# Embedding lookups, pairwise dot products and a three-layer MLP

A Trainium2 kernel in raw Bass, and a series of changes to it. Each change is traced through the code, then its result is given.

The kernel processes eight chunks of 256 samples, each as two tiles of 128. Nineteen tables are gathered by indirect DMA and transposed on the tensor engine, while eight 1000-row tables are looked up by matmuls of `table_hi` and `table_lo` with one-hot units held in four `onehot` slots. The scalar and vector engines move the results from `p_et` into `et`, Gram matmuls give all pairwise products, and `samp`, `prod` and `zt` pick and transpose the wanted pairs for three MLP layers. Each chunk's queue also carries the prior chunk's MLP and the next chunk's one-hot units. Every engine has its own queue, and counted semaphores such as `oh_built`, `oh_used`, `et_moved`, `gram_moved` and `mlp_filled` order all reuse of buffers.

## The inputs

The reference program's inputs, by name, type and shape:

~~~text
dense_ctx: float32 [2048, 16]
ids: int32 [2048, 27]
tbl_0: float32 [1250, 128]
tbl_1: float32 [1250, 128]
tbl_2: float32 [125000, 128]
tbl_3: float32 [1000, 128]
tbl_4: float32 [1250, 128]
tbl_5: float32 [12500, 128]
tbl_6: float32 [12500, 128]
tbl_7: float32 [1250, 128]
tbl_8: float32 [12500, 128]
tbl_9: float32 [1250, 128]
tbl_10: float32 [12500, 128]
tbl_11: float32 [12500, 128]
tbl_12: float32 [1000, 128]
tbl_13: float32 [1000, 128]
tbl_14: float32 [1000, 128]
tbl_15: float32 [12500, 128]
tbl_16: float32 [1250, 128]
tbl_17: float32 [1250, 128]
tbl_18: float32 [1000, 128]
tbl_19: float32 [1000, 128]
tbl_20: float32 [1000, 128]
tbl_21: float32 [1000, 128]
tbl_22: float32 [12500, 128]
tbl_23: float32 [12500, 128]
tbl_24: float32 [1250, 128]
tbl_25: float32 [1250, 128]
tbl_26: float32 [1000, 128]
W_top1: float32 [367, 512]
b_top1: float32 [512]
W_top2: float32 [512, 256]
b_top2: float32 [256]
W_top3: float32 [256, 1]
~~~

## The kernel

This version passes the check below.

~~~python
import numpy as np
import concourse.bass as bass
from concourse import mybir
from contextlib import ExitStack
BATCH = 2048
EMB = 128
CTX = 16
TABLE_ROWS = [1250, 1250, 125000, 1000, 1250, 12500, 12500, 1250, 12500, 1250, 12500, 12500, 1000, 1000,
              1000, 12500, 1250, 1250, 1000, 1000, 1000, 1000, 12500, 12500, 1250, 1250, 1000]
FEATS = len(TABLE_ROWS)
H1, H2 = 512, 256
SMALL = 1000
NO = 8
ONEHOT_TABLES = [f for f in range(FEATS) if TABLE_ROWS[f] == SMALL][:NO]
GATHER_TABLES = [f for f in range(FEATS) if f not in ONEHOT_TABLES]
NG = FEATS - NO
SLOTS = GATHER_TABLES + ONEHOT_TABLES
KROWS = 125
KCH = SMALL // KROWS
TILE = 128
CHUNK = 2 * TILE
CHUNKS = BATCH // CHUNK
PAIR = 2
TILES = PAIR * CHUNK // TILE
RADIUS = (FEATS - 1) // 2
NB = 3
PAIRS = FEATS // NB * RADIUS
CTX_ROWS = 6
K1 = PAIRS + CTX_ROWS
def groups(total, count):
    sizes = [total // count + (g < total % count) for g in range(count)]
    return [(sum(sizes[:g]), sizes[g]) for g in range(count)]
GATHER_GROUPS = groups(NG, 5)
def pair_rows():
    iu = np.triu_indices(FEATS, k=1)
    row_of = {(a, b): k for k, (a, b) in enumerate(zip(*iu))}
    rows = np.full((NB, K1), -1)
    for b in range(NB):
        for q in range(PAIRS):
            n, r = b * (FEATS // NB) + q // RADIUS, 1 + q % RADIUS
            x, y = SLOTS[n], SLOTS[(n + r) % FEATS]
            rows[b, q] = row_of[(min(x, y), max(x, y))]
        for q in range(CTX_ROWS):
            if b * CTX_ROWS + q < CTX:
                rows[b, PAIRS + q] = len(iu[0]) + b * CTX_ROWS + q
    return rows
def build(nc, a):
    fp32, fp32r, i32 = mybir.dt.float32, mybir.dt.float32r, mybir.dt.int32
    ALU, ACT = mybir.AluOpType, mybir.ActivationFunctionType
    ctx = ExitStack()
    with ctx:
        def sb(name, shape, dt):
            return ctx.enter_context(nc.sbuf_tensor(name, shape, dt))
        def pb(name, shape, dt):
            return ctx.enter_context(nc.psum_tensor(name, shape, dt))
        def sem(name):
            return ctx.enter_context(nc.semaphore(name))
        def sems(name, n):
            return [sem(f"{name}{k}") for k in range(n)]
        SW = (FEATS + RADIUS) * 32
        OH_SLOTS = 4
        table_hi = sb("table_hi", [KROWS, NO, KCH * EMB], fp32r)
        table_lo = sb("table_lo", [KROWS, NO, KCH * EMB], fp32r)
        gath = sb("gath", [TILE, TILES, NG, EMB], fp32)
        et = sb("et", [EMB, 2, TILE * 32], fp32)
        onehot = sb("onehot", [KROWS, OH_SLOTS, 2, 2, CHUNK], fp32r)
        idx = sb("idx", [TILE, TILES, NG], i32)
        ids_bc = sb("ids_bc", [KROWS, NO, CHUNK], i32)
        gram = sb("gram", [128, 2, FEATS * 32], fp32)
        samp = sb("samp", [TILE, SW], fp32)
        prod = sb("prod", [TILE, 2, NB * PAIRS], fp32)
        zt = sb("zt", [K1, NB, CHUNK], fp32)
        zt_hi = sb("zt_hi", [K1, NB, CHUNK], fp32r)
        zt_lo = sb("zt_lo", [K1, NB, CHUNK], fp32r)
        h1 = sb("h1", [128, H1 // 128, CHUNK], fp32)
        h2 = sb("h2", [128, H2 // 128, CHUNK], fp32)
        y_sb = sb("y_sb", [1, 2, CHUNK], fp32)
        w1_hi = sb("w1_hi", [K1, NB, H1], fp32r)
        w1_lo = sb("w1_lo", [K1, NB, H1], fp32r)
        w2 = sb("w2", [128, H1 // 128, H2], fp32)
        w3 = sb("w3", [128, H2 // 128], fp32)
        b1 = sb("b1", [128, H1 // 128], fp32)
        b2 = sb("b2", [128, H2 // 128], fp32)
        ident = sb("ident", [128, 128], fp32)
        rowno = sb("rowno", [KROWS, KCH], fp32)
        late = gath[0:KROWS, 2:TILES, :, :].rearrange("p k s d -> p (k s d)")
        raw = [samp[0:KROWS, 0:KCH * EMB], gram[0:KROWS, :, :].rearrange("p k c -> p (k c)")[:, 0:KCH * EMB],
               h1[0:KROWS, :, :].rearrange("p m s -> p (m s)"), *(late[:, s * KCH * EMB:(s + 1) * KCH * EMB] for s in range(3))]
        RAWS = len(raw)
        w1_raw = gath[0:K1, 2:TILES, :, :].rearrange("p k s d -> p (k s d)")[:, 3 * KCH * EMB:3 * KCH * EMB + NB * H1]
        EB = 4
        p_et = [pb(f"p_et{s}", [128, 512], fp32) for s in range(EB)]
        p_gram = [pb(f"p_gram{s}", [128, 512], fp32) for s in range(2)]
        p_mlp = [pb(f"p_mlp{s}", [128, 512], fp32) for s in range(2)]
        idx_loaded = sems("idx_loaded", TILES)
        bc_loaded = sem("bc_loaded")
        bc_pair_loaded = sem("bc_pair_loaded")
        ctx_loaded = sem("ctx_loaded")
        raw_loaded = sems("raw_loaded", RAWS)
        rowno_loaded = sem("rowno_loaded")
        ident_loaded = sem("ident_loaded")
        w1_loaded = sem("w1_loaded")
        weights_loaded = sem("weights_loaded")
        gathered = [sems(f"gathered{k}_", len(GATHER_GROUPS)) for k in range(TILES)]
        out_stored = sems("out_stored", 2)
        tiles_begun = sem("tiles_begun")
        hi_made = sem("hi_made")
        lo_made = sem("lo_made")
        w1_hi_made = sem("w1_hi_made")
        w1_lo_made = sem("w1_lo_made")
        pad_zeroed = sem("pad_zeroed")
        oh_built = sems("oh_built", OH_SLOTS)
        oh_used = sems("oh_used", OH_SLOTS)
        chunk_built = sem("chunk_built")
        tile_transposed = sems("tile_transposed", TILES)
        et_filled = sem("et_filled")
        et_moved = sems("et_moved", 2)
        gram_filled = sems("gram_filled", 2)
        gram_moved = sems("gram_moved", 2)
        samp_ready = sem("samp_ready")
        prod_ready = sems("prod_ready", 2)
        mlp_filled = sems("mlp_filled", 2)
        zt_ready = sem("zt_ready")
        zt_hi_made = sem("zt_hi_made")
        zt_split = sem("zt_split")
        h1_ready = sem("h1_ready")
        h2_ready = sem("h2_ready")
        y_ready = sems("y_ready", 2)
        NWEIGHTS = 4
        UNITS = NO * 2 // OH_SLOTS
        GB = TILE // 16
        GRAMS = GB // 2
        MLP_USES = 3
        NTB = len(GATHER_GROUPS)
        assert NO == 2 * EB == 8 and NTB == EB + 1
        EVEN, ODD = (NTB + 1) // 2, NTB // 2
        def moves_before(c, engine):
            return 2 + c * (2 * (EVEN, ODD)[engine] + 2)
        def bank_of_table(t):
            return 2 * (t // 4) + t % 2, (t // 2) % 2
        def bank_of_tile(k, g):
            return p_et[g % EB if k == 0 else 2 + g % 2]
        def number(h, p):
            return PAIR * h + p
        def before(h, p):
            return (h, 0) if p else (h - 1, 1)
        def after(h, p):
            return (h + 1, 0) if p else (h, 1)
        def onehot_bank_ready(eng, h, p, bank):
            u = 2 * (bank // 2) + 1
            eng.wait_ge(oh_used[(4 * u + 3) % OH_SLOTS], UNITS * number(h, p) + (4 * u + 3) // OH_SLOTS + 1)
        def onehot_bank(bank):
            t = 4 * (bank // 2) + bank % 2
            return (et_slots(et, NG + t, 3, 0, 2)[:, ::2, :, :],
                    p_et[bank][:, :].rearrange("p (t k s) -> p t k s", t=2, k=2))
        def transposes_ready(eng, h, p, k, g):
            if g == NTB - 1:
                eng.wait_ge(tile_transposed[2 * p + k], h + 1)
            else:
                eng.wait_ge(et_filled, (NTB - 1) * (2 * number(h, p) + k) + g + 1)
        def transposed(k, g):
            s0, n = GATHER_GROUPS[g]
            return (et_slots(et, s0, n, k, 1),
                    bank_of_tile(k, g)[:, 0:n * TILE].rearrange("p (t k s) -> p t k s", t=n, k=1))
        block = ctx.enter_context(nc.Block())
        @block.sync
        def _(sp):
            def load_idx(h, p, k):
                tile = 2 * p + k
                sp.dma_start(idx[:, tile, :], a["ids_gather"][bass.ds(h * TILES + tile, 1), :, :].rearrange("o p f -> (o p) f")
                             ).then_inc(idx_loaded[tile], 16)
            def load_bc(h, p):
                sp.dma_start(ids_bc[:, :, :], a["ids_onehot"][bass.ds(number(h, p), 1), :, :].to_broadcast([KROWS, NO, CHUNK])
                             ).then_inc(bc_loaded, 16)
            def load_first_bc(t, n, loaded):
                sp.dma_start(ids_bc[:, t:t + n, :], a["ids_onehot"][0:1, t:t + n, :].to_broadcast([KROWS, n, CHUNK])).then_inc(loaded, 16)
            def load_ctx(h, p):
                sp.dma_start(zt[PAIRS:K1, :, :], a["ctx"][bass.ds(number(h, p), 1), :, :, :].rearrange("o q b s -> (o q) b s")
                             ).then_inc(ctx_loaded, 16)
            def load_raw(t):
                if t >= RAWS:
                    sp.wait_ge(lo_made, t - RAWS + 1)
                sp.dma_start(raw[t % RAWS], a["tables_onehot"][t]).then_inc(raw_loaded[t % RAWS], 16)
            def store_y(h, p):
                sp.wait_ge(y_ready[p], h + 1)
                sp.dma_start(a["out"][bass.ds(number(h, p), 1), :], y_sb[0:1, p, :]).then_inc(out_stored[p], 16)
            def during(h, p, idx_ahead, bc_ahead, first=False):
                if idx_ahead:
                    sp.wait_ge(tile_transposed[2 * p], h + 1)
                    load_idx(h + 1, p, 0)
                if not first:
                    sp.wait_ge(zt_split, number(h, p))
                    load_ctx(h, p)
                    store_y(*before(h, p))
                if idx_ahead:
                    sp.wait_ge(tile_transposed[2 * p + 1], h + 1)
                    load_idx(h + 1, p, 1)
                if bc_ahead:
                    sp.wait_ge(chunk_built, number(h, p) + 2)
                    load_bc(h + 1, p)
            for p in range(PAIR):
                sp.sem_inc(out_stored[p], 16)
            load_idx(0, 0, 0)
            load_raw(0)
            sp.dma_start(rowno[:, :], a["rowno"]).then_inc(rowno_loaded, 16)
            load_first_bc(0, 2, bc_pair_loaded)
            load_raw(1)
            load_raw(2)
            load_idx(0, 0, 1)
            load_raw(3)
            load_first_bc(2, NO - 2, bc_loaded)
            for t in range(4, RAWS):
                load_raw(t)
            sp.dma_start(w1_raw, a["w1"].rearrange("p b m -> p (b m)")).then_inc(w1_loaded, 16)
            for t in range(RAWS, NO):
                load_raw(t)
            for k in range(2):
                load_idx(0, 1, k)
            sp.wait_ge(chunk_built, 1)
            load_bc(0, 1)
            load_ctx(0, 0)
            during(0, 0, True, True, first=True)
            with sp.Fori(0, CHUNKS // PAIR - 2) as h:
                during(h, 1, True, True)
                during(h + 1, 0, True, True)
            during(CHUNKS // PAIR - 2, 1, True, True)
            during(CHUNKS // PAIR - 1, 0, False, False)
            during(CHUNKS // PAIR - 1, 1, False, False)
            store_y(CHUNKS // PAIR - 1, 1)
            for p in range(PAIR):
                sp.wait_ge(out_stored[p], 16 * (CHUNKS // PAIR + 1))
        @block.gpsimd
        def _(pool):
            def gather_tiles(h):
                for tile in range(TILES):
                    pool.wait_ge(idx_loaded[tile], 16 * (h + 1))
                    if not isinstance(h, int):
                        pool.wait_ge(tile_transposed[tile], h)
                    elif tile == 2:
                        pool.wait_ge(lo_made, NO)
                        pool.wait_ge(w1_lo_made, 1)
                    pool.sem_inc(tiles_begun, 1)
                    for g, (s0, n) in enumerate(GATHER_GROUPS):
                        for s in range(s0, s0 + n):
                            pool.indirect_dma_start(
                                gath[:, tile, s, :], None, a[f"tbl_{GATHER_TABLES[s]}"],
                                bass.IndirectOffsetOnAxis(ap=idx[:, tile, s:s + 1], axis=0),
                            ).then_inc(gathered[tile][g], 16)
            gather_tiles(0)
            with pool.Fori(1, CHUNKS // PAIR) as h:
                gather_tiles(h)
        @block.tensor
        def _(pe):
            def onehot_tables(h, p, u):
                c = number(h, p)
                if isinstance(c, int) and c == 0:
                    pe.wait_ge(lo_made, 2 * u + 2)
                elif u % 2 == 0:
                    pe.wait_ge(et_moved[0], moves_before(c - 1, 0) + EVEN * (1 + u // 2))
                    pe.wait_ge(et_moved[1], moves_before(c - 1, 1) + (1 if u == 0 else 2 * ODD))
                for part in range(4):
                    v = 4 * u + part
                    pe.wait_ge(oh_built[v % OH_SLOTS], UNITS * c + v // OH_SLOTS + 1)
                    for k in range(2):
                        kk = 2 * part + k
                        for t in (0, 1):
                            bank, half = bank_of_table(2 * u + t)
                            for tab in (table_hi, table_lo):
                                last = nc.tensor.matmul(p_et[bank][:, half * CHUNK:(half + 1) * CHUNK],
                                                        tab[:, 2 * u + t, kk * EMB:(kk + 1) * EMB], onehot[:, v % OH_SLOTS, k, t, :],
                                                        start=(kk == 0 and tab is table_hi), stop=(kk == KCH - 1 and tab is table_lo))
                    last.then_inc(oh_used[v % OH_SLOTS], 1)
            def transpose_batch(h, p, k, g):
                c, tile = number(h, p), 2 * p + k
                s0, n = GATHER_GROUPS[g]
                pe.wait_ge(gathered[tile][g], 16 * n * (h + 1))
                engine, n_moved = ((0, -1), (0, 0), (1, -1), (1, 0), (0, 1))[g] if k == 0 else ((0, 2), (1, 2), (0, 4), (1, 3), (0, 5))[g]
                pe.wait_ge(et_moved[engine], moves_before(c, engine) + n_moved)
                for s in range(s0, s0 + n):
                    last = nc.tensor.transpose(bank_of_tile(k, g)[:, (s - s0) * TILE:(s - s0 + 1) * TILE],
                                               gath[:, tile, s, :], ident[:, :])
                last.then_inc(tile_transposed[tile] if g == NTB - 1 else et_filled, 1)
            def gram_batch(h, p, k, b):
                c = number(h, p)
                if b == 0:
                    for engine in range(2):
                        pe.wait_ge(et_moved[engine], moves_before(c, engine) + (k + 1) * (EVEN, ODD)[engine])
                uses = GRAMS * (2 * c + k) + b // 2
                if not (isinstance(uses, int) and uses == 0):
                    pe.wait_ge(gram_moved[b % 2], uses)
                for q in range(4):
                    stat = et[:, k, 128 * (4 * b + q):128 * (4 * b + q + 1)]
                    mov = stat.rearrange("p (j f) -> p j f", f=32)[:, :, 0:FEATS]
                    last = nc.tensor.matmul(p_gram[b % 2][:, q * 4 * FEATS:(q + 1) * 4 * FEATS], stat, mov, start=True, stop=True)
                last.then_inc(gram_filled[b % 2], 1)
            def pairs(h, p, k):
                c = number(h, p)
                pe.wait_ge(prod_ready[k], c + 1)
                for b in range(NB):
                    last = nc.tensor.transpose(p_mlp[k][0:PAIRS, b * TILE:(b + 1) * TILE],
                                               prod[:, k, b * PAIRS:(b + 1) * PAIRS], ident[:, :])
                last.then_inc(mlp_filled[k], 1)
            def layer1(h, p):
                c = number(h, p)
                pe.wait_ge(zt_split, c + 1)
                for m in range(H1 // 128):
                    for b in range(NB):
                        for n, (w, z) in enumerate(((w1_hi, zt_hi), (w1_hi, zt_lo), (w1_lo, zt_hi))):
                            last = nc.tensor.matmul(p_mlp[m // 2][:, (m % 2) * CHUNK:(m % 2 + 1) * CHUNK],
                                                    w[:, b, m * 128:(m + 1) * 128], z[:, b, :],
                                                    start=(b == 0 and n == 0), stop=(b == NB - 1 and n == 2))
                    if m % 2 == 1:
                        last.then_inc(mlp_filled[m // 2], 1)
            def layer2(h, p):
                c = number(h, p)
                pe.wait_ge(h1_ready, H1 // 128 * (c + 1))
                for m in range(H2 // 128):
                    for k in range(H1 // 128):
                        last = nc.tensor.matmul(p_mlp[0][:, m * CHUNK:(m + 1) * CHUNK], w2[:, k, m * 128:(m + 1) * 128],
                                                h1[:, k, :], start=(k == 0), stop=(k == H1 // 128 - 1))
                last.then_inc(mlp_filled[0], 1)
            def layer3(h, p):
                c = number(h, p)
                pe.wait_ge(h2_ready, H2 // 128 * (c + 1))
                for k in range(H2 // 128):
                    last = nc.tensor.matmul(p_mlp[1][0:1, 0:CHUNK], w3[:, k:k + 1], h2[:, k, :],
                                            start=(k == 0), stop=(k == H2 // 128 - 1))
                last.then_inc(mlp_filled[1], 1)
            def chunk(h, p, first=False, final=False):
                prior, nxt = before(h, p), after(h, p)
                for g in range(NTB):
                    transpose_batch(h, p, 0, g)
                if not first:
                    pairs(*prior, 0)
                for b in range(GB):
                    gram_batch(h, p, 0, b)
                    if b == 1 and not first:
                        pairs(*prior, 1)
                    if b == 3 and not first:
                        layer1(*prior)
                    if b in (1, 5) and not final:
                        onehot_tables(*nxt, b // 4)
                    if b >= GB - NTB:
                        transpose_batch(h, p, 1, b - (GB - NTB))
                if not first:
                    layer2(*prior)
                for b in range(GB):
                    gram_batch(h, p, 1, b)
                    if b == 1 and not final:
                        onehot_tables(*nxt, 2)
                    if b == 3 and not first:
                        layer3(*prior)
                    if b == 5 and final:
                        pairs(h, p, 0)
                if not final:
                    onehot_tables(*nxt, 3)
            for u in range(NO // 2):
                onehot_tables(0, 0, u)
            pe.wait_ge(ident_loaded, 16)
            pe.wait_ge(pad_zeroed, 1)
            chunk(0, 0, first=True)
            pe.wait_ge(weights_loaded, 16 * NWEIGHTS)
            pe.wait_ge(w1_lo_made, 1)
            with pe.Fori(0, CHUNKS // PAIR - 1) as h:
                chunk(h, 1)
                chunk(h + 1, 0)
            end = (CHUNKS // PAIR - 1, 1)
            chunk(*end, final=True)
            pairs(*end, 1)
            layer1(*end)
            layer2(*end)
            layer3(*end)
        @block.scalar
        def _(act):
            act.dma_start(ident[:, :], a["ident"]).then_inc(ident_loaded, 16)
            def make_hi(t):
                act.wait_ge(raw_loaded[t % RAWS], 16 * (t // RAWS + 1))
                nc.scalar.copy(table_hi[:, t, :], raw[t % RAWS]).then_inc(hi_made, 1)
            def move_onehot(h, p, bank):
                onehot_bank_ready(act, h, p, bank)
                nc.scalar.copy(*onehot_bank(bank)).then_inc(et_moved[0], 1)
            def move_transposed(h, p, k, g):
                transposes_ready(act, h, p, k, g)
                nc.scalar.copy(*transposed(k, g)).then_inc(et_moved[0], 1)
            def move_gram(h, p, k, b):
                c = number(h, p)
                act.wait_ge(gram_filled[b % 2], GRAMS * (2 * c + k) + b // 2 + 1)
                for j in range(4):
                    src = p_gram[b % 2][32 * j:32 * j + 32, 0:16 * FEATS].rearrange("p (q c m) -> p q c m", q=4, c=4)[:, :, j, :]
                    dst = gram[32 * j:32 * j + 32, k, :].rearrange("p (m g) -> p g m", m=FEATS)[:, 4 * b:4 * b + 4, :]
                    last = nc.scalar.copy(dst, src)
                last.then_inc(gram_moved[b % 2], 1)
            def pick_pairs(h, p, k):
                act.wait_ge(samp_ready, 2 * number(h, p) + k + 1)
                nc.scalar.copy(prod[:, k, :].rearrange("p (n r) -> p n r", r=RADIUS), skewed(samp)).then_inc(prod_ready[k], 1)
            def make_zt_hi(h, p):
                c = number(h, p)
                act.wait_ge(ctx_loaded, 16 * (c + 1))
                act.wait_ge(zt_ready, 2 * (c + 1))
                nc.scalar.copy(zt_hi[:, :, :], zt[:, :, :]).then_inc(zt_hi_made, 1)
            def relu1(h, p):
                for m in range(H1 // 128):
                    if m % 2 == 0:
                        act.wait_ge(mlp_filled[m // 2], MLP_USES * number(h, p) + 2)
                    nc.scalar.activation(h1[:, m, :], p_mlp[m // 2][:, (m % 2) * CHUNK:(m % 2 + 1) * CHUNK],
                                         ACT.Relu, bias=b1[:, m:m + 1]).then_inc(h1_ready, 1)
            def relu2(h, p):
                act.wait_ge(mlp_filled[0], MLP_USES * number(h, p) + 3)
                for m in range(H2 // 128):
                    nc.scalar.activation(h2[:, m, :], p_mlp[0][:, m * CHUNK:(m + 1) * CHUNK],
                                         ACT.Relu, bias=b2[:, m:m + 1]).then_inc(h2_ready, 1)
            def chunk(h, p, first=False, final=False):
                prior = before(h, p)
                for g in range(0, NTB, 2):
                    move_transposed(h, p, 0, g)
                for b in range(GB):
                    move_gram(h, p, 0, b)
                    if b == 1 and not first:
                        make_zt_hi(*prior)
                    if b == 3 and not first:
                        relu1(*prior)
                    if b >= GB - NTB and (b - (GB - NTB)) % 2 == 0:
                        move_transposed(h, p, 1, b - (GB - NTB))
                pick_pairs(h, p, 0)
                if not first:
                    relu2(*prior)
                for b in range(GB):
                    move_gram(h, p, 1, b)
                if not final:
                    for bank in (0, 1):
                        move_onehot(*after(h, p), bank)
                pick_pairs(h, p, 1)
            for t in range(NO):
                make_hi(t)
                if t == 5:
                    act.wait_ge(w1_loaded, 16)
                    nc.scalar.copy(w1_hi[:, :, :].rearrange("p b m -> p (b m)"), w1_raw).then_inc(w1_hi_made, 1)
            for dst, src in ((w2, "w2"), (w3, "w3"), (b1, "b1"), (b2, "b2")):
                act.dma_start(dst[:], a[src]).then_inc(weights_loaded, 16)
            for bank in (0, 1):
                move_onehot(0, 0, bank)
            chunk(0, 0, first=True)
            act.wait_ge(weights_loaded, 16 * NWEIGHTS)
            with act.Fori(0, CHUNKS // PAIR - 1) as h:
                chunk(h, 1)
                chunk(h + 1, 0)
            end = (CHUNKS // PAIR - 1, 1)
            chunk(*end, final=True)
            make_zt_hi(*end)
            relu1(*end)
            relu2(*end)
        @block.vector
        def _(dve):
            nc.vector.memset(et[:, :, :].rearrange("p k (s f) -> p (k s) f", f=32)[:, :, FEATS:32], 0.0).then_inc(pad_zeroed, 1)
            dve.wait_ge(rowno_loaded, 16)
            def make_lo(t):
                dve.wait_ge(hi_made, t + 1)
                nc.vector.tensor_tensor(table_lo[:, t, :], raw[t % RAWS], table_hi[:, t, :].bitcast(fp32),
                                        ALU.subtract).then_inc(lo_made, 1)
            def build_onehot(h, p, v):
                c, t, s = number(h, p), 2 * (v // 4), v % OH_SLOTS
                if isinstance(c, int) and c == 0:
                    if v == 0:
                        dve.wait_ge(bc_pair_loaded, 16)
                    elif v == 4:
                        dve.wait_ge(bc_loaded, 16)
                elif v == 0:
                    dve.wait_ge(bc_loaded, 16 * (c + 1))
                uses = UNITS * c + v // OH_SLOTS
                if not (isinstance(uses, int) and uses == 0):
                    dve.wait_ge(oh_used[s], uses)
                kk = 2 * (v % 4)
                shape = [KROWS, 2, 2, CHUNK]
                nc.vector.tensor_tensor(onehot[:, s, :, :, :], ids_bc[:, t:t + 2, :].unsqueeze(1).to_broadcast(shape),
                                        rowno[:, kk:kk + 2].unsqueeze(2).unsqueeze(3).to_broadcast(shape), ALU.is_equal).then_inc(oh_built[s], 1)
                if v == 2 * NO - 1:
                    dve.drain().then_inc(chunk_built, 1)
            def move_onehot(h, p, bank):
                onehot_bank_ready(dve, h, p, bank)
                nc.vector.tensor_copy(*onehot_bank(bank)).then_inc(et_moved[1], 1)
            def move_transposed(h, p, k, g):
                transposes_ready(dve, h, p, k, g)
                nc.vector.tensor_copy(*transposed(k, g)).then_inc(et_moved[1], 1)
            def turn_gram(h, p, k):
                c = number(h, p)
                if not (isinstance(c, int) and c == 0 and k == 0):
                    bh, bp = (h, p) if k == 1 else before(h, p)
                    dve.wait_ge(prod_ready[1 - k], number(bh, bp) + 1)
                for s in range(2):
                    dve.wait_ge(gram_moved[s], GRAMS * (2 * c + k + 1))
                nc.vector.transpose(samp[:, 0:FEATS * 32], gram[:, k, :])
                nc.vector.transpose(samp[:, FEATS * 32:SW], gram[:, k, 0:RADIUS * 32]).then_inc(samp_ready, 1)
            def move_pairs(h, p, k):
                dve.wait_ge(mlp_filled[k], MLP_USES * number(h, p) + 1)
                nc.vector.tensor_copy(zt[0:PAIRS, :, k * TILE:(k + 1) * TILE],
                                      p_mlp[k][0:PAIRS, 0:NB * TILE].rearrange("p (b s) -> p b s", b=NB)).then_inc(zt_ready, 1)
            def make_zt_lo(h, p):
                dve.wait_ge(zt_hi_made, number(h, p) + 1)
                nc.vector.tensor_tensor(zt_lo[:, :, :], zt[:, :, :], zt_hi[:, :, :].bitcast(fp32), ALU.subtract).then_inc(zt_split, 1)
            def move_y(h, p):
                dve.wait_ge(mlp_filled[1], MLP_USES * number(h, p) + 3)
                dve.wait_ge(out_stored[p], 16 * (h + 1))
                nc.vector.tensor_copy(y_sb[0:1, p, :], p_mlp[1][0:1, 0:CHUNK]).then_inc(y_ready[p], 1)
            def chunk(h, p, first=False, final=False):
                prior, nxt = before(h, p), after(h, p)
                def build(*units):
                    if not final:
                        for v in units:
                            build_onehot(*nxt, v)
                for g in range(1, NTB, 2):
                    move_transposed(h, p, 0, g)
                build(0)
                if not first:
                    move_pairs(*prior, 0)
                build(1)
                if not first:
                    move_pairs(*prior, 1)
                build(2, 3)
                if not first:
                    make_zt_lo(*prior)
                build(4, 5, 6, 7)
                move_transposed(h, p, 1, 1)
                build(8, 9)
                move_transposed(h, p, 1, 3)
                build(10, 11)
                turn_gram(h, p, 0)
                build(12, 13, 14, 15)
                if not first:
                    move_y(*prior)
                if final:
                    move_pairs(h, p, 0)
                turn_gram(h, p, 1)
                if not final:
                    for bank in (2, 3):
                        move_onehot(*nxt, bank)
            build_onehot(0, 0, 0)
            for u in range(NO // 2):
                make_lo(2 * u)
                make_lo(2 * u + 1)
                for v in range(4 * u, 4 * u + 4):
                    if v > 0:
                        build_onehot(0, 0, v)
            for bank in (2, 3):
                move_onehot(0, 0, bank)
            dve.wait_ge(w1_hi_made, 1)
            nc.vector.tensor_tensor(w1_lo[:, :, :].rearrange("p b m -> p (b m)"), w1_raw,
                                    w1_hi[:, :, :].rearrange("p b m -> p (b m)").bitcast(fp32), ALU.subtract).then_inc(w1_lo_made, 1)
            chunk(0, 0, first=True)
            with dve.Fori(0, CHUNKS // PAIR - 1) as h:
                chunk(h, 1)
                chunk(h + 1, 0)
            end = (CHUNKS // PAIR - 1, 1)
            chunk(*end, final=True)
            move_pairs(*end, 1)
            make_zt_lo(*end)
            move_y(*end)
def skewed(samp):
    v = samp[:, 32:]
    return bass.AP(v.tensor, v.offset, [v.ap[0], [33, FEATS], [32, RADIUS]])
def et_slots(et, s0, n, k, tiles):
    return et[:, k:k + tiles, :].rearrange("p k (s f) -> p f k s", f=32)[:, s0:s0 + n, :, :]
def kernel(**inputs):
    import concourse.bacc as bacc
    from concourse import mybir
    from concourse.bass_utils import run_bass_kernel_spmd
    x = {name: np.asarray(v) for name, v in inputs.items()}
    ids = x["ids"].reshape(BATCH // TILE, 4, 32, FEATS).transpose(0, 2, 1, 3).reshape(BATCH, FEATS)
    arrays = {f"tbl_{f}": x[f"tbl_{f}"] for f in GATHER_TABLES}
    arrays["ids_gather"] = np.ascontiguousarray(ids[:, GATHER_TABLES].reshape(BATCH // TILE, TILE, NG))
    arrays["ids_onehot"] = np.ascontiguousarray(ids[:, ONEHOT_TABLES].reshape(BATCH // CHUNK, CHUNK, NO).transpose(0, 2, 1))
    arrays["tables_onehot"] = np.stack([x[f"tbl_{f}"].reshape(KROWS, KCH * EMB) for f in ONEHOT_TABLES])
    ctx = np.zeros((NB * CTX_ROWS, BATCH), x["dense_ctx"].dtype)
    ctx[:CTX] = x["dense_ctx"].T
    arrays["ctx"] = np.ascontiguousarray(ctx.reshape(NB, CTX_ROWS, BATCH // CHUNK, CHUNK).transpose(2, 1, 0, 3))
    rows = pair_rows()
    w1 = np.zeros((NB, K1, H1), x["W_top1"].dtype)
    w1[rows >= 0] = x["W_top1"][rows[rows >= 0]]
    arrays["w1"] = np.ascontiguousarray(w1.transpose(1, 0, 2))
    arrays["w2"] = np.ascontiguousarray(x["W_top2"].reshape(H1 // 128, 128, H2).transpose(1, 0, 2))
    arrays["w3"] = np.ascontiguousarray(x["W_top3"].reshape(H2 // 128, 128).T)
    arrays["b1"] = np.ascontiguousarray(x["b_top1"].reshape(H1 // 128, 128).T)
    arrays["b2"] = np.ascontiguousarray(x["b_top2"].reshape(H2 // 128, 128).T)
    arrays["ident"] = np.eye(128, dtype=np.float32)
    arrays["rowno"] = np.arange(KROWS * KCH, dtype=np.float32).reshape(KROWS, KCH)
    nc = bacc.Bacc("TRN2", target_bir_lowering=False, num_devices=1)
    a = {n: nc.dram_tensor(f"in_{n}", v.shape, mybir.dt.from_np(v.dtype), kind="ExternalInput").ap() for n, v in arrays.items()}
    a["out"] = nc.dram_tensor("out_y", (BATCH // CHUNK, CHUNK), mybir.dt.float32, kind="ExternalOutput").ap()
    build(nc, a)
    r = run_bass_kernel_spmd(nc, [{f"in_{n}": v for n, v in arrays.items()}], core_ids=[0])
    return r.results[0]["out_y"].reshape(BATCH, 1)
~~~

## The check

Each version is built for the chip and then run in the instruction-level simulator with its race detector on. The run must end, and the outputs must be finite and agree with the reference within bounds. A version can fail by a data race (a PSUM bank conflict among them), a semaphore race, a deadlock, NaN or inf, wrong values, a read of memory that it has not written, or a refusal by the build. The simulator fills memory that was never written with NaN and refuses most reads of bytes that still belong to an earlier tile.

## Change 1, to the kernel above

~~~diff
--- before.py
+++ after.py
@@ -99,6 +99,7 @@
         raw_loaded = sems("raw_loaded", RAWS)
         rowno_loaded = sem("rowno_loaded")
         ident_loaded = sem("ident_loaded")
+        distance_made = sem("distance_made")
         w1_loaded = sem("w1_loaded")
         weights_loaded = sem("weights_loaded")
         gathered = [sems(f"gathered{k}_", len(GATHER_GROUPS)) for k in range(TILES)]
@@ -127,6 +128,8 @@
         h2_ready = sem("h2_ready")
         y_ready = sems("y_ready", 2)
         NWEIGHTS = 4
+        ACT_UNIT = 2
+        distance = h2[0:KROWS, :, :]
         UNITS = NO * 2 // OH_SLOTS
         GB = TILE // 16
         GRAMS = GB // 2
@@ -217,6 +220,7 @@
             for k in range(2):
                 load_idx(0, 1, k)
             sp.wait_ge(chunk_built, 1)
+            sp.wait_ge(oh_built[ACT_UNIT % OH_SLOTS], UNITS)
             load_bc(0, 1)
             load_ctx(0, 0)
             during(0, 0, True, True, first=True)
@@ -338,7 +342,7 @@
                         pairs(*prior, 1)
                     if b == 3 and not first:
                         layer1(*prior)
-                    if b in (1, 5) and not final:
+                    if b in (2, 5) and not final:
                         onehot_tables(*nxt, b // 4)
                     if b >= GB - NTB:
                         transpose_batch(h, p, 1, b - (GB - NTB))
@@ -417,7 +421,7 @@
                     move_gram(h, p, 0, b)
                     if b == 1 and not first:
                         make_zt_hi(*prior)
-                    if b == 3 and not first:
+                    if b == 5 and not first:
                         relu1(*prior)
                     if b >= GB - NTB and (b - (GB - NTB)) % 2 == 0:
                         move_transposed(h, p, 1, b - (GB - NTB))
~~~

The change adds semaphore `distance_made`, constant `ACT_UNIT` and the view `distance` of `h2`, makes the sync engine wait on `oh_built[2]` before `load_bc(0, 1)`, and moves the first in-chunk `onehot_tables` call and `relu1` to later `b`. Two things are to be checked: whether `oh_built[2]` reaches `UNITS` without needing that load, and whether the reordered scalar and tensor queues, with the vector queue, contain no cycle of waits.

`UNITS` is `NO * 2 // OH_SLOTS` = 4. For the first chunk the vector engine builds v = 0 to 15, and v = 2, 6, 10 and 14 each add 1 to `oh_built[2]`, four in all. They wait on `bc_pair_loaded` and `bc_loaded` at 16, both fed by `load_first_bc`, and on `oh_used[2]` up to 3, fed by `onehot_tables(0, 0, u)`. `load_bc(0, 1)` raises `bc_loaded` to the 32 that the second chunk's units await, so the sync engine's new wait is met without it.

The tensor queue now runs `pairs(*prior, 1)` at b = 1, `onehot_tables(*nxt, 0)` at 2 (2 // 4 = 0) and `layer1` at 3. The vector queue has the matching order: `move_pairs(*prior, 1)`, `build(2, 3)`, `make_zt_lo`.

Ahead of `relu1` the scalar queue awaits Gram batches 0 to 5 and group 0 of tile k = 1. The tensor queue issues these without `h1_ready`, which only `layer2` awaits, after the loop. Its group 4 transpose needs a move standing behind `relu1`, but `relu1` needs only `layer1`, issued at b = 3. Every wait points to earlier work, so no cycle exists.

Verdict: it passes the check.

Result: the version passed the check.

## Change 2, on top of change 1

~~~diff
--- before.py
+++ after.py
@@ -129,7 +129,7 @@
         y_ready = sems("y_ready", 2)
         NWEIGHTS = 4
         ACT_UNIT = 2
-        distance = h2[0:KROWS, :, :]
+        distance = [h2[0:KROWS, :, :], prod[0:KROWS, :, :].rearrange("p k q -> p (k q)")[:, 0:2 * CHUNK].rearrange("p (t s) -> p t s", t=2)]
         UNITS = NO * 2 // OH_SLOTS
         GB = TILE // 16
         GRAMS = GB // 2
@@ -342,7 +342,7 @@
                         pairs(*prior, 1)
                     if b == 3 and not first:
                         layer1(*prior)
-                    if b in (2, 5) and not final:
+                    if b in (1, 5) and not final:
                         onehot_tables(*nxt, b // 4)
                     if b >= GB - NTB:
                         transpose_batch(h, p, 1, b - (GB - NTB))
@@ -434,9 +434,30 @@
                     for bank in (0, 1):
                         move_onehot(*after(h, p), bank)
                 pick_pairs(h, p, 1)
+            def build_onehot(v):
+                t, s = 2 * (v // 4), v % OH_SLOTS
+                if v // OH_SLOTS > 0:
+                    act.wait_ge(oh_used[s], v // OH_SLOTS)
+                    act.wait_ge(oh_built[s], v // OH_SLOTS)
+                for k in range(2):
+                    kk = 2 * (v % 4) + k
+                    nc.scalar.activation(distance[k], ids_bc[:, t:t + 2, :], ACT.Abs, bias=rowno[:, kk:kk + 1], scale=-1.0).then_inc(distance_made, 1)
+                for k in range(2):
+                    act.wait_ge(distance_made, 2 * (v // 4) + k + 1)
+                    last = nc.scalar.activation(onehot[:, s, k, :, :], distance[k], ACT.Relu, bias=1.0, scale=-1.0)
+                last.then_inc(oh_built[s], 1)
             for t in range(NO):
                 make_hi(t)
+                if t == 3:
+                    act.wait_ge(rowno_loaded, 16)
+                    act.wait_ge(bc_pair_loaded, 16)
+                    build_onehot(ACT_UNIT)
                 if t == 5:
+                    act.wait_ge(bc_loaded, 16)
+                    build_onehot(4 + ACT_UNIT)
+                if t == 7:
+                    build_onehot(8 + ACT_UNIT)
+                    build_onehot(12 + ACT_UNIT)
                     act.wait_ge(w1_loaded, 16)
                     nc.scalar.copy(w1_hi[:, :, :].rearrange("p b m -> p (b m)"), w1_raw).then_inc(w1_hi_made, 1)
             for dst, src in ((w2, "w2"), (w3, "w3"), (b1, "b1"), (b2, "b2")):
@@ -542,7 +563,7 @@
                 make_lo(2 * u)
                 make_lo(2 * u + 1)
                 for v in range(4 * u, 4 * u + 4):
-                    if v > 0:
+                    if v > 0 and v % 4 != ACT_UNIT:
                         build_onehot(0, 0, v)
             for bank in (2, 3):
                 move_onehot(0, 0, bank)
~~~

The change has the scalar engine build first-chunk one-hot units with `v % 4 == ACT_UNIT` through two `distance` views, drops them from the vector engine's loop, and returns the first `onehot_tables` call to `b == 1`. Two things are to be checked: whether `h2` and `prod` hold no live data while `distance` uses them, and whether the `oh_used`, `oh_built` and `hi_made` waits at start-up form no cycle.

`h2` is otherwise written by `relu2` and `prod` by `pick_pairs`, both in the scalar queue behind the start-up loop. The `raw` staging uses `samp`, `gram`, `h1` and `gath`, so neither buffer is live. The `prod` row has 2 * 351 = 702 elements, and the view takes 512. Each `ACT.Abs` fills its view, and `distance_made` at 2 * (v // 4) + k + 1 orders the `ACT.Relu` after it. Before the next unit refills the views, the scalar engine waits for `oh_built[s]` from the previous unit's last `ACT.Relu`.

Unit 2 stands after `make_hi(3)` and needs only loads. Unit 6 follows `make_hi(5)` and needs `oh_used[2]` at 1, from tensor unit 0, which needs `lo_made` at 2. Unit 10 follows `make_hi(7)` and needs tensor unit 1, with `lo_made` at 4. Unit 14 needs tensor unit 2, with `lo_made` at 6. Each `make_lo` these rest on awaits a `make_hi` already ahead in the scalar queue, so no cycle closes. The four increments reach `UNITS` after the scalar engine's last read of `ids_bc`; with `chunk_built`, which covers the vector engine's reads, they release `load_bc(0, 1)`.

Verdict: it passes the check.

Result: the version passed the check.

## Change 3, on top of change 2

~~~diff
--- before.py
+++ after.py
@@ -342,7 +342,7 @@
                         pairs(*prior, 1)
                     if b == 3 and not first:
                         layer1(*prior)
-                    if b in (1, 5) and not final:
+                    if b in (2, 5) and not final:
                         onehot_tables(*nxt, b // 4)
                     if b >= GB - NTB:
                         transpose_batch(h, p, 1, b - (GB - NTB))
@@ -563,7 +563,7 @@
                 make_lo(2 * u)
                 make_lo(2 * u + 1)
                 for v in range(4 * u, 4 * u + 4):
-                    if v > 0 and v % 4 != ACT_UNIT:
+                    if v > 0:
                         build_onehot(0, 0, v)
             for bank in (2, 3):
                 move_onehot(0, 0, bank)
~~~

The change makes the vector engine's first-chunk loop build every unit above 0 while the scalar engine's `build_onehot` calls stay, and moves the first in-chunk `onehot_tables` call to `b == 2`. Two things are to be checked: whether each use of `onehot` slot 2 has one writer and one `oh_built[2]` increment, and whether the moved call keeps the waits of `pairs`, `onehot_tables` and `layer1` free of a cycle.

The vector loop now calls `build_onehot(0, 0, 2)`. Its `uses` is 0, so it waits on no `oh_used`; it writes `onehot` slot 2 and adds 1 to `oh_built[2]`. The scalar engine's `build_onehot(ACT_UNIT)` also has v // 4 = 0, skips both slot waits and writes slot 2 with `ACT.Relu`. Before that write it awaits `raw_loaded`, `rowno_loaded`, `bc_pair_loaded` and its own `distance_made`; no vector instruction feeds any of them. The two writes of slot 2 are unordered.

The harm is real. The vector engine's unit 6 needs `oh_used[2]` at 1, which its own unit 2 can earn, so a late scalar write can put unit 2's rows over unit 6. A second fault is the count: `oh_built[2]` gets eight increments where four are meant. The clash over unit 2 comes first, at the slot's first use.

The moved call itself is harmless: `pairs(*prior, 1)`, `onehot_tables(*nxt, 0)`, `layer1` match the vector order `move_pairs(*prior, 1)`, `build(2, 3)`, `make_zt_lo`. The version races on `onehot`.

Verdict: it fails with a data race.

Result: the version failed with a data race.

~~~text
RaceCondition: Single-core race (core 0)
WRITE(onehot) without proper synchronization with prior op WRITE(onehot) which is DVE instruction #6, but this WRITE is only synchronized with DVE instructions through #0.
Prior Instruction I-2870 : DVE TensorTensor out=[dt.float32r@onehot_set+2048:[[4096, 125], [1, 1024]]] in=[dt.int32@ids_bc_set:[[2048, 125], [0, 2], [1, 512]], dt.float32@rowno_set+4:[[8, 125], [1, 2], [0, 2], [0, 256]]] op=AluOpType.is_equal  update:S[oh_built2]++1
Current Instruction I-2269 : ACT Activation wait:S[distance_made]>=1 out=[dt.float32r@onehot_set+2048:[[4096, 125], [1, 512]]] in=[dt.float32@h2_set:[[512, 125], [1, 512]], 1, -1, 0] func=ActivationFunctionType.Relu 
~~~

## Change 4, on top of change 2

~~~diff
--- before.py
+++ after.py
@@ -220,7 +220,6 @@
             for k in range(2):
                 load_idx(0, 1, k)
             sp.wait_ge(chunk_built, 1)
-            sp.wait_ge(oh_built[ACT_UNIT % OH_SLOTS], UNITS)
             load_bc(0, 1)
             load_ctx(0, 0)
             during(0, 0, True, True, first=True)
@@ -342,7 +341,7 @@
                         pairs(*prior, 1)
                     if b == 3 and not first:
                         layer1(*prior)
-                    if b in (1, 5) and not final:
+                    if b in (2, 5) and not final:
                         onehot_tables(*nxt, b // 4)
                     if b >= GB - NTB:
                         transpose_batch(h, p, 1, b - (GB - NTB))
~~~

The change removes the sync engine's wait on `oh_built[ACT_UNIT % OH_SLOTS]` before `load_bc(0, 1)` and moves the first in-chunk `onehot_tables` call from `b == 1` to `b == 2`. Two things are to be checked: whether the moved call leaves the tensor and vector queues free of a cycle of waits, and whether `chunk_built` orders every first-chunk read of `ids_bc`, on either engine, before that load.

The tensor queue now issues `pairs(*prior, 1)` at b = 1, `onehot_tables(*nxt, 0)` at b = 2 and `layer1` at b = 3. The vector queue has `move_pairs(*prior, 1)`, then `build(2, 3)`, then `make_zt_lo`, so each wait is fed by something already issued. The `gram_batch` with b = 2 needs only the move of b = 0. No cycle arises here.

`chunk_built` is raised by `dve.drain()` after the vector engine's unit 15. That unit waits for `oh_used[3]` at 3, so tensor unit 2 has consumed v = 11 and, before it, v = 10 in slot 2. Through that chain the semaphore covers the scalar engine up to the last `ACT.Relu` of unit 10.

Unit 14 belongs to the scalar engine. Its two `ACT.Abs` instructions read `ids_bc[:, 6:8, :]`, and the first wait outside the scalar queue for its `oh_built[2]` increment is in tensor unit 3, which unit 15's build does not need. `load_bc(0, 1)` rewrites all eight tables of `ids_bc` after `chunk_built`, and the earlier `lo_made` waits of its queue stop at 2. The DMA write is unordered with those reads, and unit 14 can take the second chunk's ids: a data race on `ids_bc`.

Verdict: it fails with a data race.

Result: the version failed with a data race.

~~~text
RaceCondition: Single-core race (core 0)
WRITE(ids_bc) without proper synchronization with prior op READ(ids_bc) which is Activation instruction #23, but this WRITE is only synchronized with Activation instructions through #21. The current op is SDMA packets on HWDGE queue of SP (qSPDynamicHW) engines 0,1,2,3,4 (#16 on engine 0).
Prior Instruction I-2299 : ACT Activation out=[dt.float32@prod_set:[[702, 125], [1, 512]]] in=[dt.int32@ids_bc_set+1536:[[2048, 125], [1, 512]], dt.float32@rowno_set+5:[[8, 125], [1, 1]], -1, 0] func=ActivationFunctionType.Abs  update:S[distance_made]++1
[cut]
~~~
